# A change to a kernel

A Trainium2 kernel in raw Bass. Each change is traced through the code before it is run; then its result is given, and at the end why.

## The inputs

The reference program's inputs, by name, type and shape:

~~~text
x: float32 [4, 256, 256]
ctx_512: float32 [4, 256, 64]
mask_SxS2_bk1: bool [256, 256]
mask_BxS2_bf0: bool [4, 256]
L0_attn_wq: float32 [256, 2048]
L0_attn_wk: float32 [256, 512]
L0_attn_wv: float32 [256, 512]
L0_attn_wo: float32 [2048, 256]
L0_xattn_Wq: float32 [64, 64]
L0_xattn_bq: float32 [64]
L0_xattn_Wk: float32 [64, 64]
L0_xattn_bk: float32 [64]
L0_ffn_weight: float32 [256, 256]
L0_ffn_scale: float32 [256]
L0_ffn_expert_masks: float32 [32, 256, 256]
L0_ffn_router_w: float32 [32, 256]
~~~

## The kernel

This version passes the check below. Parts that the changes do not touch are left out, as marked.

~~~python
import concourse.bass as bass
from concourse import mybir
from contextlib import ExitStack
B, S, H = 4, 256, 256
NH, NG, D = 16, 4, 128
HG = NH // NG
CHUNK, NCH, TOPK = 32, 8, 4
E_N = 32
CTX = 64
P = 128
KC = H // P
TT = S // P
NT = B * TT
STEPS = NG * 2
SEGS = NT + E_N - 1
SEG_ROWS = (SEGS + 1) // 4
ROW = 264
# ... lines 18 to 21 left out
NCAND = NCH - 1
USES = {0: ["K", "Q", "V0", "V1"], 1: ["Q"], 2: ["K", "Q"], 3: ["Q"],
        4: ["K", "Q"], 5: ["Q"], 6: ["K", "Q"], 7: ["Q"]}
USE0 = {l: sum(len(USES[m]) for m in range(l)) for l in range(9)}
ROPE0 = {l: sum(u in ("K", "Q") for m in range(l) for u in USES[m]) for l in range(9)}
N_USE, N_ROPE, PRE = USE0[8], ROPE0[8], 3
# ... lines 28 to 36 stand in the diff
        def sb(name, shape, dt=fp32):
            return ctx.enter_context(nc.sbuf_tensor(name, shape, dt))
        def pb(name, shape, dt=fp32):
# ... lines 40 to 51 stand in the diff
        xscore = sb("xscore", [P, NT, ROW])
        xnrow = sb("xnrow", [P, TT, H])
        xnT_hi = sb("xnT_hi", [P, KC, S], f32r)
        xnT_lo = sb("xnT_lo", [P, KC, S], f32r)
        qs = sb("qs", [P, 2, 2, 2, S])
        qt, swap = qs[:, 0], qs[:, 1]
        kt = sb("kt", [P, 2, S + NCH])
        values = sb("values", [P, TT, NG * D])
        pp = sb("pp", [P, 4, 384])
        probs, pT = pp[:, 0:2], pp[:, 2:4]
        oT_hi = sb("oT_hi", [P, 2, S], f32r)
        oT_lo = sb("oT_lo", [P, 2, S], f32r)
        tab_sb = sb("tab_sb", [P, 4, S])
        cos_sb, sin_sb, cosq_sb, sinq_sb = (tab_sb[:, i] for i in range(4))
        con_all = sb("con_all", [P, 256 + P])
        con, id_sb = con_all[:, 0:256], con_all[:, 256:256 + P]
        id_bf = sb("id_bf", [P, P], bf16)
        ct_bf = sb("ct_bf", [P, 3, P], bf16)
        cau_bf, tri_bf = ct_bf[:, 0], ct_bf[:, 1:3]
        post = sb("post", [P, TT, H])
        bias_x = sb("bias_x", [P, TT, H], bf16)
        smask_sb = sb("smask_sb", [P, TT, S], u8)
        kmask_sb = sb("kmask_sb", [P, B, S], u8)
        small = sb("small", [P, 512])
        xw_all = sb("xw_all", [CTX, 2 * CTX + 2])
        xw_sb = xw_all[:, 0:2 * CTX].rearrange("p (a n) -> p a n", a=2)
        xb_sb = xw_all[:, 2 * CTX:2 * CTX + 2]
        ffn_sb = sb("ffn_sb", [P, KC * H + KC * E_N])
# ... lines 80 to 99 stand in the diff
        iota_j = con[:, 104:104 + SEGS]
        bound = con[:, 144:151]
        tile_no = con[:, 152:159]
        eps2, neg_half2 = con[:, 176:178], con[:, 178:180]
        token = con[:, 160:168]
        nm = [small[:, 4 * i:4 * i + 4] for i in range(2)]
# ... lines 106 to 122 left out
        lnm, lsum = small[:, 200:202], small[:, 202:204]
# ... lines 124 to 126 left out
        ot = banks[:, 6]
        y_flat = banks[:, 7]
        y = y_flat.rearrange("p (t n) -> p t n", t=TT)
        sums_flat = banks[:, :, :].rearrange("p b n -> p (b n)")[:, 2 * 512 - H:2 * 512 + (NT - 1) * H]
        x0_loaded, cross_loaded, masks_loaded = sem("x0_loaded"), sem("cross_loaded"), sem("masks_loaded")
        weight_loaded = [sem(f"weight_loaded{i}") for i in range(len(SLICES))]
        w_hi_ready, w_lo_ready = sem("w_hi_ready"), sem("w_lo_ready")
        normed_rows_ready, xnT_in_bank, xnT_hi_ready, xnT_lo_ready = sem("normed_rows_ready"), sem("xnT_in_bank"), sem("xnT_hi_ready"), sem("xnT_lo_ready")
        proj_filled, proj_read_by_act, proj_read_by_dve = sem("proj_filled"), sem("proj_read_by_act"), sem("proj_read_by_dve")
        sin_part_ready, rotation_done, chunk_sums_ready = sem("sin_part_ready"), sem("rotation_done"), sem("chunk_sums_ready")
        recips_ready = sem("recips_ready")
        scores_ready, row_min_ready, exp_ready, probs_ready = sem("scores_ready"), sem("row_min_ready"), sem("exp_ready"), sem("probs_ready")
        probsT_in_bank, probsT_ready = sem("probsT_in_bank"), sem("probsT_ready")
        product_in_bank, oT_hi_ready, oT_lo_ready, output_added = sem("product_in_bank"), sem("oT_hi_ready"), sem("oT_lo_ready"), sem("output_added")
        dve_softmax, dve_ternary, dve_norm, dve_post = sem("dve_softmax"), sem("dve_ternary"), sem("dve_norm"), sem("dve_post")
        x1_ready, x1_normed, x2_ready, cross_scored = sem("x1_ready"), sem("x1_normed"), sem("x2_ready"), sem("cross_scored")
        cross_max_ready, cross_exp_ready, x2_normed, x2T_in_bank = sem("cross_max_ready"), sem("cross_exp_ready"), sem("x2_normed"), sem("x2T_in_bank")
# ... lines 144 to 150 stand in the diff
        var_eps_ready, var_eps2_ready = sem("var_eps_ready"), sem("var_eps2_ready")
        stats_ready, rstd_ready, stats2_ready, rstd2_ready = sem("stats_ready"), sem("rstd_ready"), sem("stats2_ready"), sem("rstd2_ready")
# ... lines 153 to 159 stand in the diff
        def bank(l, name):
            return (PRE + USE0[l] + USES[l].index(name)) % 2
        def rope(b, l, name):
            return PRE + N_ROPE * b + ROPE0[l] + (0 if name == "K" or l % 2 else 1)
        def need(eng, s, n):
            if not isinstance(n, int) or n > 0:
# ... lines 166 to 171 left out
        def w(name, part):
            t = w_hi if part == 0 else w_lo
            return t[:, SLICES.index(name), :]
        PARTS = ((0, 0), (0, 1), (1, 0))
        def load_row(engine, table, r):
            return nc.values_load_multi_w_load_instructions(
                seg_i[0:1, table, bass.ds(4 * r, 4)], engines=[engine], min_val=0, max_val=((NT - 1) * H, E_N - 1, (NT - 1) * P)[table],
                skip_runtime_bounds_check_because="a tile is a count of at most NT - 1 edges, and an expert lies below E_N as the last edge does")[1]
        block = ctx.enter_context(nc.Block())
        def read_back(eng, m):
            eng.dma_start(xscore[:, 2 * m:2 * m + 2, :], scratch[2 * m * P:2 * (m + 1) * P].rearrange("(i p) n -> p i n", p=P)).then_inc(back[m], 16)
        @block.sync
        def _(sp):
# ... lines 185 to 188 left out
            def load_w(i):
                sp.dma_start(raw[SLICES[i]], wsrc[SLICES[i]]).then_inc(weight_loaded[i], 16)
            sp.dma_start(rows[:, 0:TT, 0:H], xr[:, 0:TT]).then_inc(x0_loaded, 16)
            load_w(0)
            load_w(1)
            sp.dma_start(tab_sb[:, :, :].rearrange("p a s -> p (a s)"), tables).then_inc(tables_loaded, 16)
            for i in range(2, len(SLICES)):
# ... lines 196 to 211 stand in the diff
        @block.gpsimd
        def _(pool):
            def inverse_std(mv_, rstd_, s_in, n, s_out, s_add):
                pool.wait_ge(s_in, n)
                nc.gpsimd.tensor_tensor(rstd_, mv_[:, :, 1], eps2, ALU.add).then_inc(s_add, 1)
                pool.wait_ge(s_add, n)
                nc.gpsimd.tensor_tensor(rstd_, rstd_, neg_half2, ALU.pow).then_inc(s_out, 1)
            def rotate(i, r, n_, width, dst):
                sw = swap[:, i % 2, 0:width, :]
                pool.wait_ge(proj_read_by_act, n_ + 1)
                nc.gpsimd.tensor_tensor(sw, sw, (sin_sb if width == 1 else sinq_sb)[:, :].unsqueeze(1).to_broadcast([P, width, S]), ALU.mult).then_inc(sin_part_ready, 1)
                pool.wait_ge(proj_read_by_dve, r + 1)
                pool.wait_ge(sin_part_ready, r + 1)
                nc.gpsimd.tensor_tensor(dst, dst, sw, ALU.add).then_inc(rotation_done, 1)
# ... lines 226 to 228 left out
            pool.dma_start(smask_sb[:, :, :], smask.rearrange("(t p) s -> p t s", p=P)).then_inc(key_masks_loaded, 16)
            pool.dma_start(kmask_sb[:, :, :].rearrange("p b s -> p (b s)"),
                           kmask.rearrange("b s -> (b s)").rearrange("(a n) -> a n", a=1).to_broadcast([P, B * S])).then_inc(key_masks_loaded, 16)
            pool.dma_start(ffn_sb[:, :], ffw).then_inc(ffn_loaded, 16)
            pool.dma_start(fs_sb[:, :], ffscale.rearrange("(a n) -> a n", a=1).to_broadcast([P, H])).then_inc(ffn_loaded, 16)
            pool.wait_ge(tables_loaded, 16)
# ... lines 235 to 243 stand in the diff
                                r = rope(b, l, name)
                                i = PRE + ROPE0[l] + (0 if name == "K" or l % 2 else 1)
                                n_ = use(b, l, name)
                                if name == "K":
                                    g = (l // 2 + 1) % NG
                                    rotate(i, r, n_, 1, kt[:, g % 2:g % 2 + 1, 0:S])
                                else:
                                    rotate(i, r, n_, 2, qt[:, l % 2])
                    if l == 0:
                        pool.wait_ge(masks_loaded, 32 * (b + 1))
# ... lines 254 to 260 stand in the diff
                        inverse_std(mv2, rstd2, stats2_ready, 2 * (b - 1) + (1 if l == 1 else 2), rstd2_ready, var_eps2_ready)
                    if not first and l == 2:
                        cross_scores(b - 1)
            def cross_scores(p):
                pool.wait_ge(x1_normed, p + 1)
                if isinstance(p, int) and p == 0:
                    pool.wait_ge(setup_by_act, 8)
                nc.gpsimd.tensor_tensor(post[:, :, :], post[:, :, :], xscore[:, bass.ds(TT * p, TT), 0:S], ALU.mult).then_inc(cross_scored, 1)
                pool.wait_ge(cross_scored, 2 * p + 1)
                pool.wait_ge(mask_bias_ready, 2 * p + 2)
                nc.gpsimd.tensor_tensor(post[:, :, :], post[:, :, :], bias_x[:, :, :], ALU.add).then_inc(cross_scored, 1)
# ... lines 272 to 275 left out
            nc.gpsimd.memset(bias_x[:, :, :], 0.0).then_inc(tl["zeros"], 1)
            for i in range(NT):
                if i == 0:
                    pool.wait_ge(tl["places"], 1)
                nc.gpsimd.indirect_dma_start(scratch, bass.IndirectOffsetOnAxis(slot_u[:, i:i + 1], 0),
                                             rows[:, i, :], None).then_inc(tl["scattered"], 16)
            pool.wait_ge(tl["tokens"], 1)
            for i in range(NT):
                pool.wait_ge(tl["finished"], i + 1)
                nc.gpsimd.indirect_dma_start(out, bass.IndirectOffsetOnAxis(tok_u[:, i:i + 1], 0),
                                             xscore[:, i, 0:H], None).then_inc(tl["written"], 16)
            pool.wait_ge(tl["written"], 16 * NT)
        @block.scalar
        def _(act):
            act.dma_start(con_all[:, :], consts).then_inc(consts_loaded, 16)
            act.dma_start(xw_all[:, :], xw).then_inc(cross_loaded, 16)
            act.dma_start(ctx_sb, ctxT).then_inc(cross_loaded, 16)
            def split_hi(i):
                act.wait_ge(weight_loaded[i], 16)
                nc.scalar.activation(w_hi[:, i, :], raw[SLICES[i]], ACT.Copy).then_inc(w_hi_ready, 1)
            def copy_ot(dst, s_):
                nc.scalar.activation(dst, ot[:, :], ACT.Copy).then_inc(s_, 1)
            def halves(i, r, n_, bk, width):
# ... lines 299 to 301 left out
                nc.scalar.activation(swap[0:64, i % 2, 0:width, :], src[64:128], ACT.Copy)
                nc.scalar.activation(swap[64:128, i % 2, 0:width, :], src[0:64], ACT.Copy).then_inc(proj_read_by_act, 1)
# ... lines 304 to 312 left out
            spare = [sc[:, 2, :], sc[:, 3, :], y[:, :, :].rearrange("p t n -> p (t n)"), ot[:, :]]
            for i in range(4):
                act.wait_ge(setup_by_pe, i + 1)
                nc.scalar.activation(xqk[:, i % 2, (i // 2) * 512:(i // 2 + 1) * 512], spare[i][0:CTX, :], ACT.Identity,
                                     bias=xb_sb[:, i % 2:i % 2 + 1]).then_inc(setup_by_act, 1)
            for i in range(NT // 2):
                act.wait_ge(setup_by_pe, 5 + i)
                nc.scalar.activation(xscore[:, 2 * i:2 * i + 2, 0:S], spare[i].rearrange("p (t n) -> p t n", t=2), ACT.Copy,
                                     scale=CTX ** -0.5).then_inc(setup_by_act, 1)
# ... lines 322 to 324 left out
            def body(b, first, last):
                for l in range(STEPS):
# ... lines 327 to 336 left out
                    if l == 5 and not last:
                        act.wait_ge(xnT_in_bank, b + 2)
                        nc.scalar.activation(xnT_hi[:, :, :].rearrange("p k s -> p (k s)"), proj[:, bank(6, "K"), :], ACT.Copy).then_inc(xnT_hi_ready, 1)
                    if not (first and l == 0):
# ... lines 341 to 343 left out
                        nc.scalar.activation(pT[:, :, :], sc[:, 2 * qq:2 * qq + 2, 0:384], ACT.Copy).then_inc(probsT_ready, 1)
# ... lines 345 to 347 left out
                    for h in range(2):
                        nc.scalar.activation(probs[:, h, 0:P], sc[:, 2 * q + h, 0:P], ACT.Exp, bias=nm[q][:, h:h + 1],
                                             scale=-1.0, accum_out=sums[q][:, h:h + 1])
                        last_i = nc.scalar.activation(probs[:, h, P:384], sc[:, 2 * q + h, P:384], ACT.Exp,
                                                      bias=nm[q][:, 2 + h:3 + h], scale=-1.0, accum_out=sums[q][:, 2 + h:3 + h])
# ... lines 353 to 357 left out
                    if not (first and l == 0) and not (last and l == 7):
                        product_hi()
                    act.wait_ge(recips_ready, v + 1)
                    for h in range(2):
                        nc.scalar.activation(probs[:, h, 0:P], probs[:, h, 0:P], ACT.Copy, scale=rsum[q][:, h:h + 1])
                        last_i = nc.scalar.activation(probs[:, h, P:384], probs[:, h, P:384], ACT.Copy, scale=rsum[q][:, 2 + h:3 + h])
# ... lines 364 to 366 left out
                    if first and l in LATE_HI:
                        split_hi(LATE_HI[l])
                    if l == 0:
                        for i, name in enumerate(("V0", "V1")):
                            act.wait_ge(proj_filled, use(b, 0, name) + 1)
                            nc.scalar.activation(values[:, i, :], proj[:, bank(0, name), :], ACT.Copy).then_inc(proj_read_by_act, 1)
                    if not first and l != 6 and not (last and l == 7):
                        post_act(b - 1, l)
            def post_act(p, l):
# ... lines 376 to 384 left out
                if l == 7:
                    act.wait_ge(expert_ready, p + 1)
                    for t in range(TT):
                        i = nc.scalar.activation(logit[:, t, :], logit[:, t, :], ACT.Exp, bias=lnm[:, t:t + 1],
                                                 accum_out=lsum[:, t:t + 1])
# ... lines 390 to 394 left out
            nc.scalar.activation(pT[:, :, :], sc[:, 2:4, 0:384], ACT.Copy).then_inc(probsT_ready, 1)
# ... lines 396 to 401 left out
            act.wait_ge(tl["scattered"], 16 * NT)
            for m in range(1, NT // 2, 2):
                read_back(act, m)
            act.wait_ge(tl["expert_columns"], 1)
            nc.scalar.activation(expT[:, 0:4 * P], proj[:, 0], ACT.Copy)
# ... lines 407 to 414 stand in the diff
                return nc.vector.tensor_tensor(out_, a, b_, op)
            def carrier():
                dve.sem_inc(pace, 1)
            class Chain:
                def __init__(self, s, per):
# ... lines 420 to 432 left out
            def split_lo(i):
                dve.wait_ge(w_hi_ready, i + 1)
                nc.vector.tensor_tensor(w_lo[:, i, :], raw[SLICES[i]], w_hi[:, i, :].bitcast(fp32), ALU.subtract).then_inc(w_lo_ready, 1)
# ... lines 436 to 443 left out
            def row_apply(src, dst, mv_, rstd_, done):
                for t in range(TT):
                    i = nc.vector.tensor_scalar(dst[:, t, :], src[:, t, :], mv_[:, t, 0:1], rstd_[:, t:t + 1], ALU.subtract, ALU.mult)
# ... lines 447 to 449 left out
            def norm_stats(b):
# ... lines 451 to 455 left out
                row_stats(ln, rows[:, bass.ds(TT * b, TT), 0:H], bn, mv, stats_ready)
            def norm_apply(b):
                need(dve, xnT_in_bank, b)
                dve.wait_ge(rstd_ready, b + 1)
                row_apply(rows[:, bass.ds(TT * b, TT), 0:H], xnrow, mv, rstd, normed_rows_ready)
            def xt_lo(bank_):
                return nc.vector.tensor_tensor(xnT_lo[:, :, :].rearrange("p k s -> p (k s)"), bank_,
                                               xnT_hi[:, :, :].rearrange("p k s -> p (k s)").bitcast(fp32), ALU.subtract).then_inc(xnT_lo_ready, 1)
            def times_cos(n_, bk, width, dst):
                dve.wait_ge(proj_read_by_act, n_ + 1)
                tt(dst, proj[:, bk, 0:width * S].rearrange("p (h s) -> p h s", h=width),
                   (cos_sb if width == 1 else cosq_sb)[:, :].unsqueeze(1).to_broadcast([P, width, S]), ALU.mult).then_inc(proj_read_by_dve, 1)
            def chunk_sums(g, r):
                dve.wait_ge(rotation_done, r + 1)
                nc.vector.tensor_reduce(kt[:, g % 2, S:S + NCH], kt[:, g % 2, 0:S].rearrange("p (n c) -> p n c", c=CHUNK),
                                        AX.X, ALU.add).then_inc(chunk_sums_ready, 1)
# ... lines 472 to 481 left out
            xt_lo(ot[:, :])
# ... lines 483 to 493 left out
            def ternary():
                dve.wait_ge(ffn_loaded, 32)
                nc.vector.tensor_scalar(tern_flat, tern_flat, 2.0, 1.0, ALU.mult, ALU.min).then_inc(dve_ternary, 1)
                dve.wait_ge(dve_ternary, 1)
                nc.vector.tensor_scalar(tern_flat, tern_flat, -1.0, 12582912.0, ALU.max, ALU.add).then_inc(dve_ternary, 1)
# ... lines 499 to 505 stand in the diff
                q = l % 2
                s2 = sc[:, 2 * q:2 * q + 2, :]
                sm.at(v * SM_N)
                dve.wait_ge(scores_ready, v + 1)
                sm.count(tt(gate[:, :, 0:NCAND], cand.unsqueeze(1).to_broadcast([P, 2, NCAND]), s2[:, :, 384:384 + NCAND], ALU.subtract))
# ... lines 511 to 519 left out
                sm(nc.vector.scalar_tensor_tensor(selb[:, :, 0:NCAND], mark[:, :, 0:NCAND], PICKED, ncand.unsqueeze(1).to_broadcast([P, 2, NCAND]),
                                                  ALU.is_lt, ALU.mult), carry=True)
                for h in range(2):
                    view = s2[:, h, P:384].rearrange("p (n c) -> p n c", c=CHUNK)
                    i = nc.vector.tensor_tensor_reduce(out=view, in0=view, in1=selb[:, h].unsqueeze(2).to_broadcast([P, NCH, CHUNK]),
                                                       scale=1.0, scalar=3.0e38, op0=ALU.add, op1=ALU.min, accum_out=nm[q][:, 2 + h:3 + h])
# ... lines 526 to 529 left out
            def ot_lo(v1):
                dve.wait_ge(oT_hi_ready, v1 + 1)
                tt(oT_lo[:, :, :].rearrange("p k s -> p (k s)"), ot[:, :], oT_hi[:, :, :].rearrange("p k s -> p (k s)").bitcast(fp32),
                   ALU.subtract).then_inc(oT_lo_ready, 1)
            def body(b, first, last):
                for l in range(STEPS):
# ... lines 536 to 545 left out
                    if not first and l == 7:
# ... lines 547 to 552 left out
                    if not (first and l == 0):
# ... lines 554 to 556 left out
                    if first and l == 0:
                        ternary()
                    if first and l in LATE_LO:
                        split_lo(LATE_LO[l])
                    if l == 4 and not last:
                        norm_apply(b + 1)
                    if not first:
                        post_dve(b - 1, l)
                    if l == 3 and not last:
                        norm_stats(b + 1)
            POST_N = 7
# ... lines 568 to 573 stand in the diff
                nc.vector.tensor_copy(logit, ot[:, 0:TT * E_N].rearrange("p (t e) -> p t e", t=TT)).then_inc(logits_read, 1)
            def post_dve(p, l):
                base = p * POST_N
                r2 = rows[:, bass.ds(TT * p, TT), 0:H]
                if l == 1:
                    dve.wait_ge(output_added, STEPS * (p + 1))
                    tt(r2, r2, y[:, :, :], ALU.add).then_inc(x1_ready, 1)
# ... lines 581 to 583 left out
                if l == 0:
                    if isinstance(p, int) and p == 0 or not isinstance(p, int):
                        dve.wait_ge(key_masks_loaded, 32)
                    tt(bias_x[:, :, :], smask_sb[:, :, :], kmask_sb[:, bass.ds(p, 1), :].to_broadcast([P, TT, S]), ALU.max).then_inc(mask_bias_ready, 1)
                    dve.wait_ge(mask_bias_ready, 2 * p + 1)
                    nc.vector.tensor_scalar(bias_x[:, :, :], bias_x[:, :, :], NEG, None, ALU.mult).then_inc(mask_bias_ready, 1)
                if l == 2:
                    dve.wait_ge(rstd2_ready, 2 * p + 1)
                    row_apply(r2, post, mv2, rstd2, x1_normed)
                    if isinstance(p, int) and p == B - 1:
                        dve.wait_ge(x1_normed, B)
                        tt(post[:, :, :], post[:, :, :], xscore[:, TT * p:TT * (p + 1), 0:S], ALU.mult).then_inc(cross_scored, 1)
                        dve.wait_ge(cross_scored, 2 * p + 1)
                        for t in range(TT):
                            i = nc.vector.tensor_tensor_reduce(out=post[:, t, :], in0=post[:, t, :], in1=bias_x[:, t, :], scale=1.0,
                                                               scalar=2 * NEG, op0=ALU.add, op1=ALU.max, accum_out=xmx[:, t:t + 1])
                        i.then_inc(cross_scored, 1)
                if l == 3:
# ... lines 602 to 607 left out
                    nc.vector.tensor_scalar(xnm, xmx, -1.0, None, ALU.mult).then_inc(cross_max_ready, 1)
                if l == 4:
# ... lines 610 to 612 left out
                    pc(tt(xsum, xsum, xany, ALU.mult))
                    pc(nc.vector.reciprocal(xrs, xsum))
                    pc(tt(xrs, xrs, xany, ALU.mult))
                    for t in range(TT):
                        i = nc.vector.scalar_tensor_tensor(rows[:, bass.ds(TT * p + t, 1), 0:H].rearrange("p a n -> p (a n)"), post[:, t, :], xrs[:, t:t + 1],
                                                           rows[:, bass.ds(TT * p + t, 1), 0:H].rearrange("p a n -> p (a n)"), ALU.mult, ALU.add)
# ... lines 619 to 624 left out
                if l == 7:
# ... lines 626 to 633 left out
                    nc.vector.tensor_scalar(lnm, lg8x[:, :, 0], -1.0, None, ALU.mult)
                    dve.wait_ge(top_indexed, 2 * p + 2)
                    nc.vector.tensor_scalar(rows[:, bass.ds(TT * p, TT), 256:257].rearrange("p t a -> p (t a)"), idxx[:, :, 0],
                                            float(E_N - 1), None, ALU.min).then_inc(expert_ready, 1)
                    nc.vector.tensor_copy(rows[:, bass.ds(TT * p, TT), 259:260].rearrange("p t a -> p (t a)"), mv2[:, :, 0])
                    nc.vector.tensor_copy(rows[:, bass.ds(TT * p, TT), 260:261].rearrange("p t a -> p (t a)"), rstd2)
# ... lines 640 to 648 left out
            nc.vector.memset(seg_i[:, :, 0:1], 0).then_inc(tl["tables"], 1)
# ... lines 650 to 655 left out
            oh3 = oh.rearrange("p (e i) -> p i e", i=NT)
            tt(oh3, rows[:, :, 256].unsqueeze(2).to_broadcast([P, NT, E_N]), iota_e.unsqueeze(1).to_broadcast([P, NT, E_N]),
               ALU.is_equal).then_inc(tl["onehot"], 1)
# ... lines 659 to 663 left out
            run3 = run.rearrange("p (e i) -> p e i", e=E_N)
            tc(nc.vector.tensor_tensor_scan(run, cnt, zero256, 0.0, ALU.add, ALU.add))
            dve.wait_ge(tl["counts"], 2)
            wk1 = probs[:, 0, 0:256]
            tc(tt(wk1, proj[:, 0, 0:256], run, ALU.add))
            tc(tt(wk1, wk1, oh, ALU.mult))
            place = small[:, 0:NT]
            tc(nc.vector.tensor_reduce(place, wk1.rearrange("p (e i) -> p i e", i=NT), AX.X, ALU.add))
            nc.vector.tensor_copy(slot_u[:, :], place).then_inc(tl["places"], 1)
            q_c = swap[:, 0, 0, :].rearrange("p (i e) -> p i e", i=NT)
            incl = run3[:, :, NT - 1]
            tc(tt(q_c, incl.unsqueeze(1).to_broadcast([P, NT, E_N]), token.unsqueeze(2).to_broadcast([P, NT, E_N]), ALU.is_le))
            nc.vector.tensor_reduce(exp_q, q_c, AX.X, ALU.add).then_inc(tl["row_experts"], 1)
            edge_c = probs[:, 1, 0:7 * E_N].rearrange("p (i e) -> p i e", i=NT - 1)
            tc(tt(edge_c, incl.unsqueeze(1).to_broadcast([P, NT - 1, E_N]), bound.unsqueeze(2).to_broadcast([P, NT - 1, E_N]), ALU.is_lt))
            edge = small[:, 16:23]
            tc(nc.vector.tensor_reduce(edge, edge_c, AX.X, ALU.add))
            tc(tt(edge, edge, tile_no, ALU.add))
            seg_c = post[:, :, :].rearrange("p a b -> p (a b)")[:, 0:SEGS * (NT - 1)].rearrange("p (j i) -> p j i", i=NT - 1)
            tc(tt(seg_c, edge.unsqueeze(1).to_broadcast([P, SEGS, NT - 1]), iota_j.unsqueeze(2).to_broadcast([P, SEGS, NT - 1]), ALU.is_le))
            tile_f = small[:, 32:32 + SEGS]
            tc(nc.vector.tensor_reduce(tile_f, seg_c, AX.X, ALU.add))
            exp_f = small[:, 80:80 + SEGS]
            tc(tt(exp_f, iota_j, tile_f, ALU.subtract))
            nc.vector.tensor_scalar(seg_i[:, 0, 1:1 + SEGS], tile_f, float(H), None, ALU.mult)
            nc.vector.tensor_scalar(seg_i[:, 2, 1:1 + SEGS], tile_f, float(P), None, ALU.mult)
            nc.vector.tensor_copy(seg_i[:, 1, 1:1 + SEGS], exp_f).then_inc(tl["tables"], 1)
            def normalise(i):
                dve.wait_ge(back[i // 2], 16)
                if i > 3:
# ... lines 694 to 723 stand in the diff
                stage(r, False)
            stage(SEG_ROWS - 1, False, lambda k: finish(0, 0) if k == 0 else finish(1, 2) if k == 1 else None)
            finish(3, 4)
            finish(5, 6)
            finish(7, 7)
        @block.tensor
        def _(pe):
            mm = nc.tensor.matmul
            spare = [sc[:, 2, :], sc[:, 3, :], y[:, :, :].rearrange("p t n -> p (t n)"), ot[:, :]]
            def transposes(src, bank_):
                for t in range(TT):
                    for kc in range(KC):
                        i = nc.tensor.transpose(bank_[:, kc * S + t * P:kc * S + (t + 1) * P], src[:, t, kc * P:(kc + 1) * P], id_sb[:, :])
# ... lines 737 to 739 left out
            transposes(xnrow, ot).then_inc(xnT_in_bank, 1)
            def cross_attention():
                pe.wait_ge(cross_loaded, 32)
                for i in (0, 1, 2, 3):
                    if i == 3:
                        pe.wait_ge(xnT_lo_ready, 1)
                    mm(spare[i][0:CTX, :], xw_sb[:, i % 2, :], ctx_sb[:, (i // 2) * 512:(i // 2 + 1) * 512],
                       start=True, stop=True).then_inc(setup_by_pe, 1)
                for i in range(NT):
# ... lines 749 to 751 left out
                    xs = mm(spare[i // 2][:, (i % 2) * S:(i % 2 + 1) * S], xqk[:, 0, bb * S + t * P:bb * S + (t + 1) * P],
                            xqk[:, 1, bb * S:(bb + 1) * S], start=True, stop=True)
                    if i % 2:
                        xs.then_inc(setup_by_pe, 1)
# ... lines 756 to 762 left out
            def project(name, b, l, n_, bk, g):
                need(pe, proj_read_by_act, n_ - 1)
                need(pe, proj_read_by_dve, dve_seen(n_, b, l, name))
                if name == "K":
                    for n, (a, c) in enumerate(PARTS):
                        for kc in range(KC):
                            i = mm(proj[:, bk, 0:S], w("K", a)[:, kc * 512 + g * D:kc * 512 + (g + 1) * D],
                                   (xnT_hi if c == 0 else xnT_lo)[:, kc, :], start=(n + kc == 0), stop=(n == 2 and kc == KC - 1))
                elif name == "Q":
                    for h in range(2):
                        hh = 2 * (l % 2) + h
                        for n, (a, c) in enumerate(PARTS):
                            for kc in range(KC):
                                i = mm(proj[:, bk, h * S:(h + 1) * S], w(f"Q{g}", a)[:, kc * 512 + hh * D:kc * 512 + (hh + 1) * D],
                                       (xnT_hi if c == 0 else xnT_lo)[:, kc, :], start=(n + kc == 0), stop=(n == 2 and kc == KC - 1))
                else:
                    t = int(name[1])
                    for n, (a, c) in enumerate(PARTS):
                        for kc in range(KC):
                            i = mm(proj[:, bk, :], (xnT_hi if c == 0 else xnT_lo)[:, kc, t * P:(t + 1) * P],
                                   w("V", a)[:, kc * 512:(kc + 1) * 512], start=(n + kc == 0), stop=(n == 2 and kc == KC - 1))
                i.then_inc(proj_filled, 1)
            def scores(v, l):
                q, g = l % 2, l // 2
                need(pe, probsT_ready, v - 1)
                for h in range(2):
                    bk = sc[:, 2 * q + h, :]
                    mm(bk[:, 0:P], qt[:, q, h, 0:P], kt[:, g % 2, 0:P], start=True, stop=False)
# ... lines 791 to 818 left out
            pe.wait_ge(w_lo_ready, 1)
            pe.wait_ge(xnT_lo_ready, 1)
            project("K", 0, 0, 0, 0, 0)
            pe.wait_ge(w_lo_ready, 2)
# ... lines 823 to 825 left out
            def body(b, first, last):
                for l in range(STEPS):
                    v = b * STEPS + l
                    def projections():
                        if last and l >= 6:
                            return
                        for name in USES[l]:
# ... lines 833 to 835 left out
                            if first:
                                pe.wait_ge(w_lo_ready, SLICES.index(f"Q{g}") + 1)
# ... lines 838 to 864 left out
                    if not (first and l == 0) and not (last and l == 7):
                        transpose_probs(v - 1, (l - 1) % 2)
                    if not (first and l < 2):
                        if first and l % 2 == 0:
                            pe.wait_ge(w_lo_ready, SLICES.index(f"O{(l - 2) // 2}") + 1)
# ... lines 870 to 872 left out
                    if not (first and l == 0):
                        if not first and l == 7:
# ... lines 875 to 878 left out
                    if first and l == 7:
                        pe.wait_ge(w_lo_ready, len(SLICES))
                    if l == 0:
                        if first:
                            pe.wait_ge(w_lo_ready, 3)
                        for name in ("V0", "V1"):
                            project(name, b, 0, use(b, 0, name), bank(0, name), 0)
            def post_pe(p, l, v):
                if l == 6:
# ... lines 888 to 890 left out
                    transposes(post, ot).then_inc(x2T_in_bank, 1)
                if l == 7:
# ... lines 893 to 895 left out
                    for t in range(TT):
                        for kc in range(KC):
                            i = mm(ot[:, t * E_N:(t + 1) * E_N], post[:, kc, t * P:(t + 1) * P], rw_sb[:, kc, :], start=(kc == 0), stop=(kc == KC - 1))
# ... lines 899 to 909 left out
            mm(proj[:, 1, 0:256], tri_bf[:, 1], oh, start=True, stop=True).then_inc(tl["counts"], 1)
            mm(proj[:, 0, 0:256], tri_bf[:, 0], oh, start=True, stop=True).then_inc(tl["counts"], 1)
            pe.wait_ge(tl["row_experts"], 1)
            pe.wait_ge(tl["places"], 1)
            for i in range(NT):
                e_ = mm((proj[:, 0], y_flat)[i // 4][:, (i % 4) * P:(i % 4 + 1) * P], exp_q[:, i:i + 1].to_broadcast([P, P]), id_sb[:, :], start=True, stop=True)
            e_.then_inc(tl["expert_columns"], 1)
            pe.wait_ge(tl["zeros"], 1)
            pe.wait_ge(tl["scattered"], 16 * NT)
            for m in (1, 2, 3, 4, 5, 1, 2, 3):
                mm(banks[:, m, :], id_bf[:, :], bias_x[:, :, :].rearrange("p t s -> p (t s)"), start=True, stop=False, skip_group_check=True)
            def transpose_sorted(m):
                pe.wait_ge(tl["normed"], 2 * m + 2)
                need(pe, tl["sortedT"], m - 1)
                if m == 1:
                    pe.wait_ge(tl["expT"], 1)
                for i in (2 * m, 2 * m + 1):
                    for kc in range(KC):
                        t_ = nc.tensor.transpose((ot[:, :] if m % 2 == 0 else y_flat)[:, ((i % 2) * KC + kc) * P:((i % 2) * KC + kc + 1) * P],
                                                 (xnrow, post)[m % 2][:, i % 2, kc * P:(kc + 1) * P], id_sb[:, :])
                t_.then_inc(tl["transposed"], 1)
            def multiply(r, first, between=None):
                cols = load_row(mybir.EngineType.PE, 0, r)
                exs = load_row(mybir.EngineType.PE, 1, r)
# ... lines 934 to 942 stand in the diff
            transpose_sorted(0)
            transpose_sorted(1)
            pe.wait_ge(tl["tables"], 2)
            pe.wait_ge(experts_ready, E_N)
            multiply(0, True, lambda k: transpose_sorted(k + 1))
            with pe.Fori(1, SEG_ROWS) as r:
                multiply(r, False)
def kernel(x, ctx_512, mask_SxS2_bk1, mask_BxS2_bf0, L0_attn_wq, L0_attn_wk, L0_attn_wv, L0_attn_wo, L0_xattn_Wq,
# ... lines 951 to 956 left out
    inv = (1.0 / np.float32(10000.0) ** (np.arange(0, D, 2, dtype=np.float32) / np.float32(D))).astype(np.float32)
    ang = (np.arange(S, dtype=np.float32)[:, None] * inv[None, :]).astype(np.float32)
    cos, sin = np.cos(ang).astype(np.float32).T, np.sin(ang).astype(np.float32).T
    p_, f_ = np.arange(P)[:, None], np.arange(P)[None, :]
    con = np.zeros((P, 256), np.float32)
# ... lines 962 to 964 left out
    con[:, 72:104] = np.arange(E_N)
    con[:, 104:104 + SEGS] = np.arange(SEGS)
    con[:, 144:151] = P * np.arange(1, NT)
    con[:, 152:159] = np.arange(1, NT)
    con[:, 176:178], con[:, 178:180] = EPS, -0.5
    con[:, 160:168] = P * np.arange(NT)[None, :] + p_
    def by_slices(a, cols):
        return lay(a.reshape(KC, P, -1, cols).transpose(1, 2, 0, 3).reshape(P, -1))
    c2, s2 = np.concatenate([cos, cos], 0), np.concatenate([-sin, sin], 0)
    arrays = {
        "x": lay(x),
        "ctxT": lay(ctx_512.reshape(B * S, CTX).T),
# ... lines 977 to 981 left out
        "wo": lay(L0_attn_wo.reshape(NH, D, H).transpose(1, 0, 2).reshape(D, NH * H)),
        "xw": lay(np.concatenate([L0_xattn_Wq.T, L0_xattn_Wk.T, L0_xattn_bq[:, None], L0_xattn_bk[:, None]], 1)),
        "ffw": lay(np.concatenate([by_slices(L0_ffn_weight.T, H), by_slices(L0_ffn_router_w.T, E_N)], 1)),
        "ffscale": lay(L0_ffn_scale),
        "masks": lay(L0_ffn_expert_masks.reshape(E_N, H, KC, P).transpose(3, 0, 2, 1).reshape(P, E_N * KC * H)),
        "tables": lay(np.concatenate([c2, s2, c2 * np.float32(-SCALE), s2 * np.float32(-SCALE)], 1)),
        "consts": lay(np.concatenate([con, np.eye(P, dtype=np.float32)], 1)),
        "causal": lay(np.concatenate([np.where(f_ <= p_, 0.0, -NEG), (p_ < f_) - 1.0, np.ones((P, P))], 1).astype(np.float32)),
# ... lines 990 to 995 left out
    out = nc.dram_tensor("out_0_dram", (B * S, H), mybir.dt.float32, kind="ExternalOutput").ap()
    scratch = nc.dram_tensor("scratch_rows", (B * S, ROW), mybir.dt.float32, kind="Internal").ap()
    program(nc, *args, out, scratch)
    r = run_bass_kernel_spmd(nc, [feeds], core_ids=[0])
    return r.results[0]["out_0_dram"].reshape(B, S, H)
~~~

## The check

Each version is built for the chip and then run in the instruction-level simulator with its race detector on. The run must end, and the outputs must be finite and agree with the reference within bounds. A version can fail by a data race, a semaphore race, a deadlock, NaN or inf, wrong values, a read of memory that it has not written, or a refusal by the build. The simulator fills memory that was never written with NaN and refuses most reads of bytes that still belong to an earlier tile. The race detector takes semaphore waits and drains, with what follows from them, as order. Queue order serves between TensorE's matmuls and transposes, except in the row-tile case below; on another engine it does not order a compute instruction's write after an earlier compute instruction's read, whatever the distance. It also counts as data races, when nothing orders them, two engines on one PSUM bank and 32-partition quadrant, reads included; two matmuls from different row tiles of one tiling mode into one bank and quadrant; and two Pool instructions in which different Q7 cores both read or both write the same 16 partitions, the cores being counted from each operand's start partition. A wait on an engine's compute instruction covers its earlier compute instructions. Most reads of SBUF or PSUM bytes last written under another tensor's name are refused, padding included.

## Change 1, to the kernel above

~~~diff
--- before.py
+++ after.py
@@ -28,9 +28,9 @@
 SLICES = ["K", "Q0", "V", "Q1", "O0", "Q2", "Q3", "O1", "O2", "O3"]
 LATE_HI = {0: 6, 1: 7, 2: 8, 3: 9}
 LATE_LO = {0: 5, 1: 6, 2: 7, 3: 8, 4: 9}
-RAW_E = 12
+XN_UNIT = 2048.0
 def program(nc, x, ctxT, smask, kmask, wq, wk, wv, wo, xw, ffw, ffscale, masks, tables, consts, causal, out, scratch):
-    fp32, f32r, bf16 = mybir.dt.float32, mybir.dt.float32r, mybir.dt.bfloat16
+    fp32, f32r, bf16, fp16 = mybir.dt.float32, mybir.dt.float32r, mybir.dt.bfloat16, mybir.dt.float16
     u32, i32, u8 = mybir.dt.uint32, mybir.dt.int32, mybir.dt.uint8
     ALU, ACT, AX = mybir.AluOpType, mybir.ActivationFunctionType, mybir.AxisListType
     with ExitStack() as ctx:
@@ -40,12 +40,13 @@
             return ctx.enter_context(nc.psum_tensor(name, shape, dt))
         def sem(name):
             return ctx.enter_context(nc.semaphore(name))
-        experts = sb("experts", [P, E_N, KC, H])
+        experts = sb("experts", [P, E_N, KC, H], fp16)
         exp_flat = experts[:, :, :, :].rearrange("p e k o -> p (e k o)")
-        raw0 = RAW_E * KC * H
+        spill = sb("spill", [P, 2048])
+        setup_in = sb("setup_in", [CTX, 3072])
         raw = {}
         for i, name in enumerate(SLICES):
-            raw[name] = exp_flat[:, raw0 + i * 1024:raw0 + (i + 1) * 1024]
+            raw[name] = exp_flat[:, i * 2048:(i + 1) * 2048].bitcast(fp32) if i < 8 else spill[:, (i - 8) * 1024:(i - 7) * 1024]
         w_hi = sb("w_hi", [P, len(SLICES), 1024], f32r)
         w_lo = sb("w_lo", [P, len(SLICES), 1024], f32r)
         rows = sb("rows", [P, NT, ROW])
@@ -80,20 +81,23 @@
         tern = ffn_sb[:, 0:KC * H].rearrange("p (k o) -> p k o", k=KC)
         rw_sb = ffn_sb[:, KC * H:KC * (H + E_N)].rearrange("p (k e) -> p k e", k=KC)
         tern_flat = tern[:, :, :].rearrange("p k o -> p (k o)")
+        tern_h = sb("tern_h", [P, KC * H], fp16)
         fs_sb = sb("fs_sb", [P, H])
-        ctx_sb = experts[0:CTX, 6:8, :, :].rearrange("p e k o -> p (e k o)")
+        ctx_sb = setup_in[:, 0:1024]
         slot_u = sb("slot_u", [P, NT], u32)
         tok_u = sb("tok_u", [P, NT], u32)
         seg_i = sb("seg_i", [P, 3, 4 * SEG_ROWS], i32)
         ct_f = probs[:, 0, :]
         lg8x = sb("lg8x", [P, TT, 8])
         idxx = sb("idxx", [P, TT, 8], u32)
-        xqk = experts[0:CTX, 8:12, :, :].rearrange("p e k o -> p (e k o)").rearrange("p (a n) -> p a n", a=2)
+        xqk = setup_in[:, 1024:3072].rearrange("p (a n) -> p a n", a=2)
         oh = xnrow[:, 0, 0:NT * E_N // 2].bitcast(bf16)
         zero256 = cos_sb
-        sortedT = qs[:, :, :, :, :].rearrange("p a b c s -> p a (b c s)")
-        expT = values[:, :, :].rearrange("p t n -> p (t n)")
-        stage_x = pp[:, :, :].rearrange("p a n -> p (a n)")[:, 0:4 * H].rearrange("p (s k n) -> p s k n", s=4, k=KC)
+        sortedT = qs[:, :, :, :, :].rearrange("p a b c s -> p (a b c s)").bitcast(fp16).rearrange("p (x k n) -> p x k n", x=2, k=KC)
+        expT = values[:, :, :].rearrange("p t n -> p (t n)").bitcast(fp16)[:, 0:NT * P]
+        stage_x = pp[:, :, :].rearrange("p a n -> p (a n)")[:, 0:4 * H].bitcast(fp16).rearrange("p (s x k n) -> p s x k n", s=4, x=2, k=KC)
+        stage_m = pp[:, :, :].rearrange("p a n -> p (a n)")[:, 4 * H:4 * H + 2 * P].bitcast(fp16).rearrange("p (s n) -> p s n", s=4)
+        weighted = spill[:, :].rearrange("p (i n) -> p i n", i=NT)
         cand = con[:, 0:7]
         ncand = con[:, 8:15]
         iota_e = con[:, 72:104]
@@ -144,7 +148,7 @@
         x2T_ready = sem("x2T_ready")
         top_found, top_indexed = sem("top_found"), sem("top_indexed")
         logits_in_bank, logits_read, expert_ready, logit_exp_ready = sem("logits_in_bank"), sem("logits_read"), sem("expert_ready"), sem("logit_exp_ready")
-        row_facts_ready = sem("row_facts_ready")
+        row_facts_ready, unit_ready = sem("row_facts_ready"), sem("unit_ready")
         x_rest_loaded, consts_loaded, tables_loaded, ffn_loaded = sem("x_rest_loaded"), sem("consts_loaded"), sem("tables_loaded"), sem("ffn_loaded")
         causal_loaded = sem("causal_loaded")
         mask_bias_ready, pace = sem("mask_bias_ready"), sem("pace")
@@ -153,7 +157,7 @@
         key_masks_loaded, experts_ready = sem("key_masks_loaded"), sem("experts_ready")
         setup_by_pe, setup_by_act, setup_by_dve = sem("setup_by_pe"), sem("setup_by_act"), sem("setup_by_dve")
         tl = {n: sem("tl_" + n) for n in ("onehot", "counts", "chain", "places", "scattered", "tokens", "row_experts", "normed", "transposed",
-                                          "sortedT", "expert_columns", "expT", "zeros", "tables", "segment", "staged", "finished", "written")}
+                                          "sortedT", "expert_columns", "expT", "zeros", "tables", "segment", "masked", "staged", "sortedT_hi", "scaled", "finished", "written")}
         back = [sem(f"tl_back{m}") for m in range(NT // 2)]
         def use(b, l, name):
             return PRE + N_USE * b + USE0[l] + USES[l].index(name)
@@ -196,16 +200,6 @@
                 load_w(i)
                 if i == 3:
                     sp.dma_start(rows[:, TT:NT, 0:H], xr[:, TT:NT]).then_inc(x_rest_loaded, 16)
-            for i in range(8):
-                if 4 * i == RAW_E:
-                    sp.wait_ge(w_lo_ready, len(SLICES))
-                    sp.wait_ge(w_hi_ready, len(SLICES))
-                if i == 1:
-                    sp.wait_ge(setup_by_pe, 8)
-                if i % 2 == 0 and i > 0:
-                    sp.wait_ge(masks_loaded, 16 * i)
-                sp.dma_start(experts[:, 4 * i:4 * i + 4].rearrange("p e k o -> p (e k o)"),
-                             masks[:, 4 * i * KC * H:4 * (i + 1) * KC * H]).then_inc(masks_loaded, 16)
             sp.wait_ge(tl["scattered"], 16 * NT)
             for m in range(0, NT // 2, 2):
                 read_back(sp, m)
@@ -235,9 +229,17 @@
             rotate(0, 0, 0, 1, kt[:, 0:1, 0:S])
             rotate(1, 1, 1, 2, qt[:, 0])
             rotate(2, 2, 2, 2, qt[:, 1])
+            def load_masks(i):
+                pool.wait_ge(w_lo_ready, i + 1)
+                pool.dma_start(experts[:, 4 * i:4 * i + 4].rearrange("p e k o -> p (e k o)"),
+                               masks[:, 4 * i * KC * H:4 * (i + 1) * KC * H]).then_inc(masks_loaded, 16)
+            load_masks(0)
+            load_masks(1)
             def body(b, first, last):
                 for l in range(STEPS):
                     v = b * STEPS + l
+                    if first and l >= 2:
+                        load_masks(l)
                     if not (last and l >= 6):
                         for name in USES[l]:
                             if name in ("K", "Q"):
@@ -254,7 +256,7 @@
                     if first and l == 0:
                         pool.wait_ge(dve_ternary, 4)
                     e_ap = experts[:, bass.ds(b * STEPS + l, 1), :, :].rearrange("p a k o -> p (a k o)")
-                    nc.gpsimd.tensor_tensor(e_ap, e_ap, tern_flat, ALU.mult).then_inc(experts_ready, 1)
+                    nc.gpsimd.tensor_tensor(e_ap, e_ap, tern_h[:, :], ALU.mult).then_inc(experts_ready, 1)
                     if l == 3 and not last:
                         inverse_std(mv, rstd, stats_ready, b + 2, rstd_ready, var_eps_ready)
                     if not first and l in (1, 4):
@@ -407,8 +409,9 @@
             nc.scalar.activation(expT[:, 4 * P:NT * P], y_flat, ACT.Copy).then_inc(tl["expT"], 1)
             for m in range(NT // 2):
                 act.wait_ge(tl["transposed"], m + 1)
-                nc.scalar.activation(sortedT[:, :, 2 * m * P:2 * (m + 1) * P].rearrange("p k (i s) -> p i k s", i=2),
-                                     (ot[:, :] if m % 2 == 0 else y_flat).rearrange("p (i k s) -> p i k s", i=2, k=KC), ACT.Copy).then_inc(tl["sortedT"], 1)
+                nc.scalar.activation(sortedT[:, 0, :, 2 * m * P:2 * (m + 1) * P].rearrange("p k (i s) -> p i k s", i=2),
+                                     (ot[:, :] if m % 2 == 0 else y_flat).rearrange("p (i k s) -> p i k s", i=2, k=KC), ACT.Copy,
+                                     scale=XN_UNIT).then_inc(tl["sortedT_hi"], 1)
         @block.vector
         def _(dve):
             def tt(out_, a, b_, op):
@@ -499,7 +502,7 @@
                 dve.wait_ge(dve_ternary, 2)
                 nc.vector.tensor_scalar(tern_flat, tern_flat, 12582912.0, None, ALU.subtract).then_inc(dve_ternary, 1)
                 dve.wait_ge(dve_ternary, 3)
-                tt(tern[:, :, :], tern[:, :, :], fs_sb[:, :].unsqueeze(1).to_broadcast([P, KC, H]), ALU.mult).then_inc(dve_ternary, 1)
+                nc.vector.tensor_copy(tern_h[:, :], tern_flat).then_inc(dve_ternary, 1)
             SM_N = 5
             sm = Chain(dve_softmax, SM_N)
             def softmax_max(v, l):
@@ -568,6 +571,8 @@
             pc = Chain(dve_post, POST_N)
             def top_weight(p):
                 dve.wait_ge(logit_exp_ready, p + 1)
+                nc.vector.tensor_scalar(lsum, lsum, XN_UNIT, None, ALU.mult).then_inc(unit_ready, 1)
+                dve.wait_ge(unit_ready, p + 1)
                 nc.vector.reciprocal(rows[:, bass.ds(TT * p, TT), 257:258].rearrange("p t a -> p (t a)"), lsum).then_inc(row_facts_ready, 1)
             def take_logits(p):
                 dve.wait_ge(logits_in_bank, p + 1)
@@ -694,30 +699,54 @@
                     dve.wait_ge(tl["transposed"], i // 2 - 1)
                 nc.vector.tensor_scalar((xnrow, post)[(i // 2) % 2][:, i % 2, :], xscore[:, i, 0:H], xscore[:, i, 259:260], xscore[:, i, 260:261],
                                         ALU.subtract, ALU.mult).then_inc(tl["normed"], 1)
+            def sorted_lo(m):
+                dve.wait_ge(tl["sortedT_hi"], m + 1)
+                nc.vector.scalar_tensor_tensor(sortedT[:, 1, :, 2 * m * P:2 * (m + 1) * P].rearrange("p k (i s) -> p i k s", i=2),
+                                               (ot[:, :] if m % 2 == 0 else y_flat).rearrange("p (i k s) -> p i k s", i=2, k=KC), XN_UNIT,
+                                               sortedT[:, 0, :, 2 * m * P:2 * (m + 1) * P].rearrange("p k (i s) -> p i k s", i=2),
+                                               ALU.mult, ALU.subtract).then_inc(tl["sortedT"], 1)
             def stage(r, first, between=None):
                 cols = load_row(mybir.EngineType.DVE, 2, r)
-                for k in range(1 if first else 0, 4):
+                begin = 1 if first else 0
+                def mask(k):
                     j = 4 * r + k - 1
+                    nc.vector.tensor_scalar(stage_m[:, k], expT[:, bass.ds(cols[k], P)], exp_f[:, bass.ds(j, 1)], None,
+                                            ALU.is_equal).then_inc(tl["masked"], 1)
+                if first:
+                    dve.wait_ge(tl["expT"], 1)
+                mask(begin)
+                for k in range(begin, 4):
+                    j = 4 * r + k - 1
+                    if k < 3:
+                        mask(k + 1)
                     if isinstance(j, int) and j < NT:
                         dve.wait_ge(tl["sortedT"], j // 2 + 1)
-                        dve.wait_ge(tl["expT"], 1)
                     need(dve, tl["segment"], j - 3)
-                    nc.vector.scalar_tensor_tensor(stage_x[:, k], expT[:, bass.ds(cols[k], P)].unsqueeze(1).to_broadcast([P, KC, P]), exp_f[:, bass.ds(j, 1)],
-                                                   sortedT[:, :, bass.ds(cols[k], P)], ALU.is_equal, ALU.mult).then_inc(tl["staged"], 1)
+                    dve.wait_ge(tl["masked"], j + 1)
+                    tt(stage_x[:, k].rearrange("p x k n -> p (x k) n"), sortedT[:, :, :, bass.ds(cols[k], P)].rearrange("p x k n -> p (x k) n"),
+                       stage_m[:, k].unsqueeze(1).to_broadcast([P, 2 * KC, P]), ALU.mult).then_inc(tl["staged"], 1)
                     if between and k < 3:
                         between(k)
             def finish(first_tile, last_tile):
                 dve.wait_ge(tl["segment"], E_N + last_tile)
                 for i in range(first_tile, last_tile + 1):
-                    nc.vector.scalar_tensor_tensor(xscore[:, i, 0:H], sums_flat[:, i * H:(i + 1) * H], xscore[:, i, 257:258],
-                                                   xscore[:, i, 0:H], ALU.mult, ALU.add).then_inc(tl["finished"], 1)
+                    nc.vector.scalar_tensor_tensor(weighted[:, i, :], sums_flat[:, i * H:(i + 1) * H], xscore[:, i, 257:258],
+                                                   fs_sb[:, :], ALU.mult, ALU.mult).then_inc(tl["scaled"], 1)
+                for i in range(first_tile, last_tile + 1):
+                    dve.wait_ge(tl["scaled"], i + 1)
+                    tt(xscore[:, i, 0:H], weighted[:, i, :], xscore[:, i, 0:H], ALU.add).then_inc(tl["finished"], 1)
             def normalise_pair(m):
                 normalise(2 * m)
                 normalise(2 * m + 1)
             normalise_pair(0)
             normalise_pair(1)
+            sorted_lo(0)
             dve.wait_ge(tl["tables"], 2)
-            stage(0, True, lambda k: normalise_pair(k + 1))
+            def next_pair(k):
+                normalise_pair(k + 1)
+                sorted_lo(k)
+            stage(0, True, next_pair)
+            sorted_lo(3)
             stage(1, False)
             nc.vector.tensor_copy(tok_u[:, :], xscore[:, :, 258]).then_inc(tl["tokens"], 1)
             with dve.Fori(2, SEG_ROWS - 1) as r:
@@ -934,9 +963,10 @@
                 for k in range(1 if first else 0, 4):
                     j = 4 * r + k - 1
                     pe.wait_ge(tl["staged"], j + 1)
-                    for kc in range(KC):
-                        i = mm(sums_flat[:, bass.ds(cols[k], H)], stage_x[:, k, kc, :],
-                               experts[:, bass.ds(exs[k], 1), kc, :].rearrange("p a n -> p (a n)"), start=False, stop=False, skip_group_check=True)
+                    for part in range(2):
+                        for kc in range(KC):
+                            i = mm(sums_flat[:, bass.ds(cols[k], H)], stage_x[:, k, part, kc, :],
+                                   experts[:, bass.ds(exs[k], 1), kc, :].rearrange("p a n -> p (a n)"), start=False, stop=False, skip_group_check=True)
                     i.then_inc(tl["segment"], 1)
                     if between and k < 3:
                         between(k)
~~~

### Trace

1. Hunks in diff order.
   - Constants: `RAW_E` is dropped; `XN_UNIT = 2048.0` and `fp16` are added.
   - Buffers: `experts` becomes fp16. `spill` and `setup_in` are new. `raw[0..7]` are fp32 views of `experts`, and `raw[8..9]` lie in `spill`.
   - Views, with one more buffer: `tern_h` is new. `ctx_sb` and `xqk` move to `setup_in`. `sortedT`, `expT`, `stage_x` and `stage_m` are fp16 views, and `weighted` is `spill`.
   - Semaphores: `unit_ready`, `masked`, `sortedT_hi` and `scaled` are new.
   - Sync: the mask loading loop and its waits are removed.
   - Pool: `load_masks(i)` is added, and the expert product reads `tern_h`.
   - Scalar: the sorted copy is scaled and increments `sortedT_hi`.
   - Vector: the last ternary step is a copy, `top_weight` scales `lsum`, and `sorted_lo`, `mask` and a two-pass `finish` are added.
   - Tensor: two parts per segment.

2. Overlay of raw and experts. `raw[i]` covers fp16 elements 2048i to 2048i+2047, which is 4096 bytes. `load_masks(i)` writes experts 4i to 4i+3, each 512 fp16 elements, so the same 4096 bytes. Does it overwrite a slice still being read? It waits `w_lo_ready >= i + 1`. `split_lo(i)` itself waited `w_hi_ready >= i + 1`, which covers the ScalarE read, and that read followed `weight_loaded[i]`. The overlay closes for i = 0, 3 and 7.

3. Do those waits hang Pool? Loads 0 and 1 need counts 1 and 2 from setup. The latest, load 7, needs 8, which is slice 7, split at l = 2 by `LATE_LO`. Pool asks at l = 7, and nothing DVE needs for its l = 2 depends on that. No cycle.

4. The load converts fp32 DRAM to fp16 SBUF. The Trainium skill, in its page on DMA, allows a cast during DMA only from GpSimd. The new issuer is `pool.dma_start`, so the operand types are legal.

5. Removed waits. The old loop held `sp.wait_ge(masks_loaded, 16 * i)` for even i > 0, so loads i and i+1 started only after all earlier loads had landed. At most two were in flight. The waits for `w_lo_ready`, `w_hi_ready` and `setup_by_pe` protected the old overlays and `ctx_sb`. Step 2 and the separate `setup_in` replace them. The `masks_loaded` spacing has no printed replacement so far.

6. The consumer is `if l == 0: pool.wait_ge(masks_loaded, 32 * (b + 1))`. For b = 0, loads 0 and 1 are issued and the wait is 32. Load 2 is issued at l = 2, after that wait, so 32 can only mean loads 0 and 1. This trip is sound.

7. At b = 0, l = 2 to 7, Pool issues loads 2, 3, 4, 5, 6 and 7. Each waits only for `w_lo_ready`. At b = 1, l = 0, Pool waits for 64 and then multiplies expert 8, which load 2 writes. The semaphore may already have 96 more increments pending beyond 32. Can 64 be met by loads other than 2 and 3? Yes. Loads 2 to 7 may be in flight together, and increments from 4, 5, 6 or 7 count toward 64 as well as those of 2 and 3.

8. Does queue order close it? All loads leave the same Pool queue, but the Trainium skill, in its page on DMA, says that the 16 engines finish independently. It also says that two DMAs in flight on one semaphore can fill each other's count before the earlier has fully landed. The Pool tensor operations between issues do not wait for DMA completion, and no printed `masks_loaded` wait lies between. At b = 2 the wait is 96, with the same ambiguity. At b = 3 it is 128, which is the whole sum and sound. The b = 1 and b = 2 waits stay open.

9. Ternary and scaling. `tern_h` is copied after `dve_ternary >= 3` and increments to 4, which Pool awaits. The factor `fs_sb` moves to `finish`, along output columns. DVE had waited `ffn_loaded >= 32`. The weight becomes 1/(2048·lsum) and the tokens are scaled by 2048, so the factors cancel. A normalised value over 256 columns is at most 16, giving 32768, inside fp16. Values hold.

10. `lsum` in place: `logit_exp_ready` precedes the scale and `unit_ready >= p + 1` precedes the reciprocal. Ordered.

11. Sizes. `sortedT` is 4096 fp16 over 2048 fp32 in `qs`. `stage_x` is 4·2·2·128 = 2048 fp16 over 1024 fp32. `stage_m` is 512 fp16 over columns 1024 to 1279 of 1536. `expT` is 1024 fp16. All fit. `q_c` lies under the low half of `sortedT`. Its reduce increments `row_experts`, PE waits for it before its transposes, and `sorted_lo` waits through `transposed` and `sortedT_hi`. Ordered.

12. Tail handshakes. `sorted_lo(0)` gives `sortedT` 1 before stage 0. At k = 1, j = 0 needs 1; `between` then normalises pair 2 and runs `sorted_lo(1)`. At k = 3, j = 2 needs 2, already issued. `transpose_sorted(2)` needs `normed` 6, `sortedT` 1 and segment 0 staged, all available before `sorted_lo(2)` needs it. `transpose_sorted(3)` needs `sortedT` 2 and `normed` 8, both given before `sorted_lo(3)`. No cycle. Each PSUM bank passes ScalarE, then DVE, then PE under semaphores.

13. Is `stage_m[0]` rewritten at row r while still read? The wait at k = 3 of row r−1 is on the mask issued at k = 2, behind the products for k = 0 and 1, so it covers them. Masks 0 and 1 of row r are safe. Mask 2 follows a wait on mask 0 of row r, which covers the whole previous row.

14. `weighted` reuses `spill` long after slices 8 and 9 were split, and PE waits for all ten `w_lo_ready`. `scaled >= i + 1` orders each addition. PE multiplies fp16 by fp16 in both parts. No fault appears here.

15. Weighing. The arithmetic, the tail and the overlays close on printed lines. The one open place is `masks_loaded`: six loads share a counter, and the waits for 64 and 96 are intermediate. That ambiguity is in program order, so a semaphore check should meet it on any schedule. A read of expert 8 before load 2 lands is the accompanying data hazard, only possible in timing. The forecast is a semaphore race; the residual doubt is whether the detector takes DMAs of one Pool queue as ordered.

Verdict before the run: it fails with a semaphore race (chance of passing: 24 in 100).

### Result

The version was refused by the build.

~~~text
AssertionError: scalar_tensor_tensor: in1 lowers to [[4096, 128], [128, 2], [1024, 2], [1, 128]], which has 3 free dimensions of more than one element; the compiler back end takes at most two besides the partition dimension (contiguous dimensions merge: slice or rearrange the operand so that they do, or issue one scalar_tensor_tensor per outer index) (the compiler back end: "ScalarTensorTensor instruction requires 2D or 3D inputs")
  line 1028, in kernel: program(nc, *args, out, scratch)
  line 415, in program: @block.vector
  line 743, in _: sorted_lo(0)
  line 704, in sorted_lo: nc.vector.scalar_tensor_tensor(sortedT[:, 1, :, 2 * m * P:2 * (m + 1) * P].rearrange("p k (i s) -> p i k s", i=2),
~~~

## Trying a fix

The message refuses `in1` of `sorted_lo(0)`'s `scalar_tensor_tensor`. In units of fp16 elements, `sortedT` steps 128 between tiles `i`, 1024 between halves `k`, and 1 over 128 columns. In the order `i k s`, 128 then 1024 cannot merge, leaving three free dimensions against the permitted two. The output has the same form. Change 1 added this instruction; the strided ScalarE copy is of another kind. A repair needs one instruction per tile `i`, with a single `sortedT` increment on the last, since a wait on it covers the first. The other `scalar_tensor_tensor` operands in `finish` have one free dimension. The patch also mends the separate fault that the refusal hid, found by steps 7 and 8: loads 2 to 7 share `masks_loaded` without spacing. The removed even-load wait returns, now on Pool.

~~~diff
--- before.py
+++ after.py
@@ -231,4 +231,6 @@
             rotate(2, 2, 2, 2, qt[:, 1])
             def load_masks(i):
+                if i % 2 == 0 and i > 0:
+                    pool.wait_ge(masks_loaded, 16 * i)
                 pool.wait_ge(w_lo_ready, i + 1)
                 pool.dma_start(experts[:, 4 * i:4 * i + 4].rearrange("p e k o -> p (e k o)"),
@@ -702,8 +704,10 @@
             def sorted_lo(m):
                 dve.wait_ge(tl["sortedT_hi"], m + 1)
-                nc.vector.scalar_tensor_tensor(sortedT[:, 1, :, 2 * m * P:2 * (m + 1) * P].rearrange("p k (i s) -> p i k s", i=2),
-                                               (ot[:, :] if m % 2 == 0 else y_flat).rearrange("p (i k s) -> p i k s", i=2, k=KC), XN_UNIT,
-                                               sortedT[:, 0, :, 2 * m * P:2 * (m + 1) * P].rearrange("p k (i s) -> p i k s", i=2),
-                                               ALU.mult, ALU.subtract).then_inc(tl["sortedT"], 1)
+                for t in range(2):
+                    at = (2 * m + t) * P
+                    i = nc.vector.scalar_tensor_tensor(sortedT[:, 1, :, at:at + P],
+                                                       (ot[:, :] if m % 2 == 0 else y_flat)[:, t * KC * P:(t + 1) * KC * P].rearrange("p (k s) -> p k s", k=KC), XN_UNIT,
+                                                       sortedT[:, 0, :, at:at + P], ALU.mult, ALU.subtract)
+                i.then_inc(tl["sortedT"], 1)
             def stage(r, first, between=None):
                 cols = load_row(mybir.EngineType.DVE, 2, r)
~~~

Each residual instruction now has at most two free dimensions, and `sortedT` still rises once per pair. Waits for 32, 64 and 96 before loads 2, 4 and 6 each cover every load issued so far, so later increments follow them and the consumers' 64 and 96 are unambiguous. The loads they await are already issued, so no cycle appears. The risk is another refusal or race deeper in the new fp16 tail, which the build had not reached. Chance of passing: 73 in 100.

The patched version passed the check.

The run confirms that the refusal is gone and that the check finds no other fault in the patched version, which was not run on a chip. The split of `sorted_lo` cures the refusal and keeps the residual part, at the price of a second vector instruction per pair. The try was too strict in saying that a repair needs one instruction per tile `i`: one per half `k` would also keep within two free dimensions, since `i` step 128 and the 128 columns merge in `sortedT`. The even-load wait was tested only together with it, so "the separate fault that the refusal hid" rests on steps 7 and 8, not on a run. That wait holds Pool until the earlier loads land, so that only the two loads of a pair can still overlap; a semaphore for each pair of loads would also separate the counts.

## Why change 1 failed

The deciding rule comes from the build's message: `scalar_tensor_tensor` takes at most two free dimensions after contiguous ones merge, and two merge only where the inner step times its count equals the outer step. Before the change the kernel kept within it, since `stage` used the instruction over `[P, KC, P]`, while the form with `i`, `k` and `s` stood only in `nc.scalar.activation`.

On a chip. The build refuses this version, so no program exists and nothing reaches a chip.

The trace in hindsight. Steps 11 and 12 went past the place. Step 11 checked that `sortedT` fits in `qs`, and step 12 followed the semaphores of `sorted_lo`. No step lowered the operands of that new instruction. Whether a pattern accepted in `activation` would also do for `nc.vector.scalar_tensor_tensor` was never asked. The same diff also folds `"p x k n -> p (x k) n"` for `tt` in `stage`, where x step 2048 and k step 1024 do merge.

Step 15 was false in saying that the tail closes on printed lines and that `masks_loaded` is the one open place. It ranked the semaphore race first, but a build refusal comes before any run, so the forecast named the wrong outcome. Steps 6 to 8 hold on the printed lines: loads 2 to 7 could be in flight together while Pool waited for 64. No run met that race, because the failing version never ran and the patched version already held the added wait.

To carry over. When a change moves a rearranged access pattern onto a different instruction, write out each operand's steps and counts after merging and compare the free dimensions with what that instruction accepts; `scalar_tensor_tensor` accepts two, whatever `activation` accepted. Do this before ranking faults that only a run could show.
